# A change to a kernel

A Trainium2 kernel in raw Bass. Each change is traced through the code before it is run; then its result is given, and at the end why.

## The inputs

From the reference program:

~~~python
kernel_name = 'mk_dlrm_tower_d1_rec_r8_3c10ce'
~~~

The reference program's inputs, by name, type and shape:

~~~text
dense_ctx: float32 [2048, 16]
ids: int32 [2048, 39]
tbl_0: float32 [1000, 64]
tbl_1: float32 [12500, 64]
tbl_2: float32 [125000, 64]
tbl_3: float32 [12500, 64]
tbl_4: float32 [1000, 64]
tbl_5: float32 [1250, 64]
tbl_6: float32 [1250, 64]
tbl_7: float32 [125000, 64]
tbl_8: float32 [1250, 64]
tbl_9: float32 [12500, 64]
tbl_10: float32 [125000, 64]
tbl_11: float32 [1000, 64]
tbl_12: float32 [12500, 64]
tbl_13: float32 [12500, 64]
tbl_14: float32 [12500, 64]
tbl_15: float32 [1000, 64]
tbl_16: float32 [1250, 64]
tbl_17: float32 [1000, 64]
tbl_18: float32 [1000, 64]
tbl_19: float32 [12500, 64]
tbl_20: float32 [1000, 64]
tbl_21: float32 [1000, 64]
tbl_22: float32 [12500, 64]
tbl_23: float32 [1000, 64]
tbl_24: float32 [1000, 64]
tbl_25: float32 [1250, 64]
tbl_26: float32 [1000, 64]
tbl_27: float32 [1250, 64]
tbl_28: float32 [1000, 64]
tbl_29: float32 [1250, 64]
tbl_30: float32 [1000, 64]
tbl_31: float32 [1000, 64]
tbl_32: float32 [1000, 64]
tbl_33: float32 [1000, 64]
tbl_34: float32 [1250, 64]
tbl_35: float32 [1000, 64]
tbl_36: float32 [1000, 64]
tbl_37: float32 [1000, 64]
tbl_38: float32 [1000, 64]
W_top1: float32 [757, 512]
b_top1: float32 [512]
W_top2: float32 [512, 256]
b_top2: float32 [256]
W_top3: float32 [256, 1]
~~~

## The kernel

This version passes the check below. Parts that the changes do not touch are left out, as marked.

~~~python
import concourse.bass as bass
from concourse import mybir
from contextlib import ExitStack
VOCABS = [1000, 12500, 125000, 12500, 1000, 1250, 1250, 125000, 1250, 12500, 125000, 1000, 12500,
          12500, 12500, 1000, 1250, 1000, 1000, 12500, 1000, 1000, 12500, 1000, 1000, 1250, 1000,
          1250, 1000, 1250, 1000, 1000, 1000, 1000, 1250, 1000, 1000, 1000, 1000]
BATCH = 2048
DIM = 64
P = 128
NF = len(VOCABS)
NPAIR = NF * (NF - 1) // 2
NDENSE = 16
H1, H2 = 512, 256
R = 32
KINDS = [dict(vocab=1000, q=32, fpg=4), dict(vocab=1250, q=40, fpg=3)]
A_FIELDS = [f for f, v in enumerate(VOCABS) if v == 1000]
B_FIELDS = [f for f, v in enumerate(VOCABS) if v == 1250]
SMALL = A_FIELDS + B_FIELDS
NS = len(SMALL)
GROUPS = []
for fields, kind in ((A_FIELDS, KINDS[0]), (B_FIELDS, KINDS[1])):
    for first in range(0, len(fields), kind["fpg"]):
# ... lines 23 to 25 left out
NG = len(GROUPS)
NGA = sum(g[0] == 32 for g in GROUPS)
MEDIUM = [f for f, v in enumerate(VOCABS) if v == 12500]
MR, MQ = 100, 125
NM = 1
MPITCH = 128
DENSE_MEDIUM = MEDIUM[:NM]
GATHERED = MEDIUM[NM:] + [f for f, v in enumerate(VOCABS) if v == 125000]
NGAT = len(GATHERED)
ORDER = SMALL + DENSE_MEDIUM + GATHERED
NL = NS + NM
POS = {f: i for i, f in enumerate(ORDER)}
TILES = BATCH // P
CHUNK = 256
TPC = CHUNK // P
CHUNKS = BATCH // CHUNK
SLOTS = 2
RING = 4
KC = (NPAIR + NDENSE + P - 1) // P
LAST_PAIRS = NPAIR - (KC - 1) * P
LAST_K = LAST_PAIRS + NDENSE
PARTS = 3
QK = 64 + NS
SK = PARTS * NF
ROUND = 12582912.0
NCOL = NM * MR + NG * R
def tower(nc, ids_sample, ids_field, rows_a, rows_b, medium, gathered, dense_t, w1, b1, w2, b2, w3,
          c_field, c_part, c_pow2, c_onehot, c_select, c_ident, y_out):
    fp32, bf16, fp16 = mybir.dt.float32, mybir.dt.bfloat16, mybir.dt.float16
    fp32r, i32, u32 = mybir.dt.float32r, mybir.dt.int32, mybir.dt.uint32
    ALU = mybir.AluOpType
    ACT = mybir.ActivationFunctionType
    AX = mybir.AxisListType
    ctx = ExitStack()
    with ctx:
        def sb(name, shape, dt):
            return ctx.enter_context(nc.sbuf_tensor(name, shape, dt))
        def sem(name):
            return ctx.enter_context(nc.semaphore(name))
# ... lines 65 to 73 left out
        w1_raw = stage[:, 0:KC * H1].rearrange("p (c n) -> p c n", n=H1)
# ... lines 75 to 85 left out
        bits = sb("bits", [P, NS, 5], i32)
        mbits = sb("mbits", [P, NM, 7], i32)
        index = sb("index", [P, SLOTS, TPC, NGAT], i32)
        grows = sb("grows", [P, SLOTS, TPC, NGAT, DIM], fp32)
        s_raw = sb("s_raw", [P, TPC, NF], fp32)
# ... lines 91 to 93 left out
        rowv = sb("rowv", [P, 2, CHUNK], fp32)
# ... lines 95 to 100 left out
        w2_hi = sb("w2_hi", [P, H1 // P, H2], fp32r)
        w2_lo = sb("w2_lo", [P, H1 // P, H2], fp32r)
        w3_s = sb("w3_s", [P, H2 // P], fp32)
        b1_s = sb("b1_s", [P, H1 // P], fp32)
        b2_s = sb("b2_s", [P, H2 // P], fp32)
        h1_raw = sb("h1_raw", [P, H1 // P, CHUNK], fp32)
        h1_hi = sb("h1_hi", [P, H1 // P, CHUNK], fp32r)
        h1_lo = sb("h1_lo", [P, H1 // P, CHUNK], fp32r)
        h2_s = sb("h2_s", [P, H2 // P, CHUNK], fp32)
        y_s = sb("y_s", [1, CHUNK], fp32)
        ps = ctx.enter_context(nc.psum_tensor("ps", [P, 8, 512], fp32))
        X = [ps[:, 3 * i:3 * i + 3, :].rearrange("p b n -> p (b n)") for i in range(2)]
        B_H1, B_ROW, B_COL, B_H2 = 3, 5, 6, 7
        B_Y = B_H1
        def h1_ps(m):
            return ps[:, B_H1 + m // 2, m % 2 * CHUNK:(m % 2 + 1) * CHUNK]
        ld_ids = sem("ld_ids")
        ld_ids_s = sem("ld_ids_s")
        ld_field = sem("ld_field")
# ... lines 120 to 122 left out
        ld_select = sem("ld_select")
        ld_ident = sem("ld_ident")
        ld_rows = [sem(f"ld_rows{g}") for g in range(NG)]
        ld_middle = [sem(f"ld_middle{i}") for i in range(2)]
        ld_small_w = sem("ld_small_w")
        ld_w = sem("ld_w")
# ... lines 129 to 140 left out
        w_lo_ready = sem("w_lo_ready")
        looked_mm = sem("looked_mm")
        bits_ready = sem("bits_ready")
        small_step = sem("small_step")
        middle_step = sem("middle_step")
        picked = sem("picked")
        index_ready = sem("index_ready")
        gathered_in = [sem(f"gathered_in{s}") for s in range(SLOTS)]
        grows_used = [sem(f"grows_used{s}") for s in range(SLOTS)]
# ... lines 150 to 154 left out
        rowv_ready = sem("rowv_ready")
# ... lines 156 to 158 left out
        h1_ready = sem("h1_ready")
        h1_hi_ready = sem("h1_hi_ready")
        h1_lo_ready = sem("h1_lo_ready")
        h2_ready = sem("h2_ready")
        h2_relu = sem("h2_relu")
        y_ready = sem("y_ready")
        y_copied = sem("y_copied")
        y_stored = sem("y_stored")
        QB = BATCH // 512
        M1, M2 = H1 // P, H2 // P
        NZ = (KC + 1) // 2
        NSW = 4
        NW = 3
        block = ctx.enter_context(nc.Block())
        @block.sync
        def _(sp):
            nc.sync.sem_inc(y_stored, 16)
            sp.dma_start(ids_f, ids_field).then_inc(ld_ids, 16)
            sp.dma_start(field_c[:, :], c_field).then_inc(ld_field, 16)
            sp.dma_start(onehot_w[:, :, :], c_onehot).then_inc(ld_onehot, 16)
            sp.dma_start(part_c[:, :], c_part).then_inc(ld_part, 16)
            half = MR // 2 * DIM
            for m in range(NM):
                for i in range(2):
                    if m:
                        sp.wait_ge(middle_used, 2 * (m - 1) + i + 1)
                    sp.dma_start(stage[0:MQ, i * half:(i + 1) * half],
                                 medium[m, :, i * half:(i + 1) * half]).then_inc(ld_middle[i], 16)
            for g, (q, n, first, used) in enumerate(GROUPS):
                if g >= RING:
                    sp.wait_ge(rows_used, g - RING + 1)
                at = (first - len(A_FIELDS)) * q
                src = rows_a[g, :, :] if g < NGA else rows_b[at:at + used, :]
                sp.dma_start(rows[0:used, g % RING, :], src).then_inc(ld_rows[g], 16)
            sp.dma_start(ident[:, :], c_ident).then_inc(ld_ident, 16)
            sp.wait_ge(middle_used, 2 * NM)
            sp.dma_start(w1_raw[:, 0:KC - 1, :],
                         w1[0:(KC - 1) * P, :].rearrange("(c p) n -> p c n", p=P)).then_inc(ld_w, 16)
            sp.dma_start(w1_raw[0:LAST_K, KC - 1, :], w1[(KC - 1) * P:NPAIR + NDENSE, :]).then_inc(ld_w, 16)
            sp.dma_start(select_w[:, :, :], c_select).then_inc(ld_select, 16)
            sp.dma_start(w2_raw, w2.rearrange("(c p) n -> p c n", p=P)).then_inc(ld_w, 16)
            sp.dma_start(z_last[LAST_PAIRS:LAST_K, :], dense_t).then_inc(ld_small_w, 16)
            sp.dma_start(b1_s[:, :], b1).then_inc(ld_small_w, 16)
            sp.dma_start(b2_s[:, :], b2).then_inc(ld_small_w, 16)
            sp.dma_start(w3_s[:, :], w3).then_inc(ld_small_w, 16)
            with nc.sync.Fori(0, CHUNKS) as c:
                sp.wait_ge(y_copied, c + 2)
                sp.dma_start(y_out[:, bass.ds(c * CHUNK, CHUNK)], y_s[:, :]).then_inc(y_stored, 16)
            sp.wait_ge(y_stored, 16 * CHUNKS + 16)
        @block.gpsimd
        def _(pool):
            pool.wait_ge(ld_ids_s, 16)
            with nc.gpsimd.Fori(0, CHUNKS // SLOTS) as it:
                for s in range(SLOTS):
                    pool.wait_ge(grows_used[s], it + 1)
                    nc.gpsimd.tensor_copy(
                        index[:, s, :, :], ids_s[:, bass.ds(it * (SLOTS * TPC) + s * TPC, TPC), NL:NF]
                    ).then_inc(index_ready, 1)
                    pool.wait_ge(index_ready, s + 1)
                    for t in range(TPC):
                        for j in range(NGAT):
                            nc.gpsimd.indirect_dma_start(
                                out=grows[:, s, t, j, :], out_offset=None, in_=gathered[j],
                                in_offset=bass.IndirectOffsetOnAxis(ap=index[:, s, t, j:j + 1].bitcast(u32), axis=0),
                            ).then_inc(gathered_in[s], 16)
                nc.gpsimd.sem_clear(index_ready)
        @block.scalar
        def _(act):
            nc.scalar.sem_inc(hot_ready, 1)
            nc.scalar.sem_inc(y_copied, 1)
            act.dma_start(ids_s[:, :, :], ids_sample).then_inc(ld_ids_s, 16)
            act.dma_start(pow2[:, :], c_pow2).then_inc(ld_pow2, 16)
            act.wait_ge(ld_part, 16)
            with nc.scalar.Fori(0, QB) as b:
                for g, (q, n, first, used) in enumerate(GROUPS):
                    act.wait_ge(bcast_ready, b * NG + g + 1)
                    nc.scalar.activation(hot[0:used, g, bass.ds(b * 512, 512)], ps[0:used, g % 7, :], ACT.Relu,
                                         bias=part_c[0:used, 10:11] if g < NGA else part_c[0:used, 11:12]
                                         ).then_inc(hot_ready, 1)
            act.wait_ge(ld_w, 16 * NW)
            nc.scalar.activation(w1_hi[:, 0:KC - 1, :], w1_raw[:, 0:KC - 1, :], ACT.Copy)
            nc.scalar.activation(w1_hi[0:LAST_K, KC - 1, :], w1_raw[0:LAST_K, KC - 1, :], ACT.Copy)
            nc.scalar.activation(w2_hi[:, :, :], w2_raw, ACT.Copy).then_inc(w_hi_ready, 1)
            act.wait_ge(ld_small_w, 16 * NSW)
            def parts_by_field(c):
                act.wait_ge(st_ready, c + 1)
                nc.scalar.activation(s_parts[:, :], ps[0:SK, B_COL, 0:CHUNK], ACT.Copy).then_inc(parts_ready, 1)
            def row_factor(c, k):
                act.wait_ge(select_ready, c * NZ + k + 1)
                if k < NZ - 1:
                    nc.scalar.activation(rowv[:, :, :], ps[:, B_ROW, :].rearrange("p (a n) -> p a n", a=2),
                                         ACT.Copy).then_inc(rowv_ready, 1)
                else:
                    nc.scalar.activation(rowv[:, 0, :], ps[:, B_ROW, 0:CHUNK], ACT.Copy)
                    nc.scalar.activation(rowv[0:LAST_PAIRS, 1, :], ps[0:LAST_PAIRS, B_ROW, CHUNK:],
                                         ACT.Copy).then_inc(rowv_ready, 1)
                act.wait_ge(z_ready, c * NZ + k + 1)
                if k < NZ - 1:
                    nc.scalar.activation(z_hi[:, 2 * k:2 * k + 2, :], z_raw[:, :, :], ACT.Copy).then_inc(z_hi_ready, 1)
                else:
                    nc.scalar.activation(z_hi[:, KC - 2, :], z_raw[:, 0, :], ACT.Copy)
                    nc.scalar.activation(z_hi[0:LAST_K, KC - 1, :], z_last[:, bass.ds(c * CHUNK, CHUNK)],
                                         ACT.Copy).then_inc(z_hi_ready, 1)
            def layers(c, last):
                row_factor(c, 1)
                row_factor(c, 2)
                for pair in range(M1 // 2):
                    act.wait_ge(h1_ready, c * (M1 // 2) + pair + 1)
                    for m in (2 * pair, 2 * pair + 1):
                        nc.scalar.activation(h1_raw[:, m, :], h1_ps(m), ACT.Relu, bias=b1_s[:, m:m + 1])
                        ins = nc.scalar.activation(h1_hi[:, m, :], h1_ps(m), ACT.Relu, bias=b1_s[:, m:m + 1])
                    ins.then_inc(h1_hi_ready, 1)
                if not last:
                    parts_by_field(c + 1)
                    row_factor(c + 1, 0)
                act.wait_ge(h2_ready, c + 1)
                for m in range(M2):
                    nc.scalar.activation(h2_s[:, m, :], ps[:, B_H2, m * CHUNK:(m + 1) * CHUNK], ACT.Relu,
                                         bias=b2_s[:, m:m + 1]).then_inc(h2_relu, 1)
                act.wait_ge(y_ready, c + 1)
                act.wait_ge(y_stored, (c + 1) * 16)
                nc.scalar.activation(y_s[:, :], ps[0:1, B_Y, 0:CHUNK], ACT.Copy).then_inc(y_copied, 1)
            parts_by_field(0)
            row_factor(0, 0)
            with nc.scalar.Fori(0, CHUNKS - 1) as c:
                layers(c, False)
            layers(CHUNKS - 1, True)
        @block.vector
        def _(dve):
            chain = [0]
            def link(ins):
                chain[0] += 1
                ins.then_inc(prep, 1)
                dve.wait_ge(prep, chain[0])
            nc.vector.sem_inc(mhot_ready, 1)
# ... lines 294 to 319 left out
            def sum_group(g):
                used = GROUPS[g][3]
                dve.wait_ge(ld_rows[g], 16)
                nc.vector.tensor_reduce(sums[0:used, NM * MR + g * R:NM * MR + (g + 1) * R],
                                        rows[0:used, g % RING, :].rearrange("p (r d) -> p r d", d=DIM), AX.X,
                                        ALU.add).then_inc(rows_used, 1)
            def cut_sums(g0, g1, lo, fpg, mask):
                hi = NM * MR + g1 * R
                link(nc.vector.tensor_copy(sum_parts[:, 0, lo:hi], sums[:, lo:hi]))
                link(nc.vector.tensor_tensor(rest[:, lo:hi], sums[:, lo:hi], sum_parts[:, 0, lo:hi], ALU.subtract))
                link(nc.vector.tensor_copy(sum_parts[:, 1, lo:hi], rest[:, lo:hi]))
                link(nc.vector.tensor_tensor(sum_parts[:, 2, lo:hi], rest[:, lo:hi], sum_parts[:, 1, lo:hi],
                                             ALU.subtract))
                small = sum_parts[:, :, NM * MR:].rearrange("p a (g r) -> p a g r", r=R)
                for f in range(fpg):
                    ins = nc.vector.tensor_scalar(blocks[:, :, g0:g1, f * R:(f + 1) * R], small[:, :, g0:g1, :],
                                                  part_c[:, mask + f:mask + f + 1], None, ALU.mult)
                ins.then_inc(blocks_ready, 1)
            for g in range(NGA):
                sum_group(g)
            dve.wait_ge(rows_used, NGA)
            dve.wait_ge(middle_used, 2 * NM)
# ... lines 342 to 348 left out
                sum_group(g)
            dve.wait_ge(rows_used, NG)
            cut_sums(NGA, NG, NM * MR + NGA * R, 3, 5)
            dve.wait_ge(w_hi_ready, 1)
            nc.vector.tensor_tensor(w1_lo[:, 0:KC - 1, :], w1_raw[:, 0:KC - 1, :],
                                    w1_hi[:, 0:KC - 1, :].bitcast(fp32), ALU.subtract)
            nc.vector.tensor_tensor(w1_lo[0:LAST_K, KC - 1, :], w1_raw[0:LAST_K, KC - 1, :],
                                    w1_hi[0:LAST_K, KC - 1, :].bitcast(fp32), ALU.subtract)
            nc.vector.tensor_tensor(w2_lo[:, :, :], w2_raw, w2_hi[:, :, :].bitcast(fp32),
                                    ALU.subtract).then_inc(w_lo_ready, 1)
            dve.wait_ge(ld_pow2, 16)
            def pick(c, t, x):
                tile = c * TPC + t
                x_small = x[:, 0:NS * R].rearrange("p (f r) -> p f r", r=R)
                x_mid = x[:, NS * R:NS * R + NM * MPITCH].rearrange("p (m r) -> p m r", r=MPITCH)
                nc.vector.tensor_tensor(
                    bits[:, :, :],
                    ids_s[:, bass.ds(tile, 1), 0:NS].rearrange("p t f -> p (t f)").unsqueeze(2).broadcast_to([P, NS, 5]),
                    pow2[:, 0:5].unsqueeze(1).broadcast_to([P, NS, 5]), ALU.bitwise_and).then_inc(bits_ready, 1)
                dve.wait_ge(looked_mm, tile + 1)
                nc.vector.tensor_tensor(
                    mbits[:, :, :],
                    mlow[:, bass.ds(tile, 1), :].rearrange("p t m -> p (t m)").unsqueeze(2).broadcast_to([P, NM, 7]),
                    pow2[:, :].unsqueeze(1).broadcast_to([P, NM, 7]), ALU.bitwise_and).then_inc(bits_ready, 1)
                dve.wait_ge(bits_ready, 2)
                for step in range(7):
                    k = 64 >> step
                    n = min(k, MR - k)
                    if step > 0:
                        dve.wait_ge(middle_step, step)
                    nc.vector.copy_predicated(x_mid[:, :, 0:n], mbits[:, :, 6 - step:7 - step].broadcast_to([P, NM, n]),
                                              x_mid[:, :, k:k + n]).then_inc(middle_step, 1)
                    if step < 5:
                        k = 16 >> step
                        if step > 0:
                            dve.wait_ge(small_step, step)
                        nc.vector.copy_predicated(
                            x_small[:, :, 0:k], bits[:, :, 4 - step:5 - step].broadcast_to([P, NS, k]),
                            x_small[:, :, k:2 * k]).then_inc(small_step, 1)
                dve.wait_ge(small_step, 5)
                nc.vector.tensor_copy(s_raw[:, t, 0:NS], x_small[:, :, 0])
                dve.wait_ge(middle_step, 7)
                nc.vector.tensor_copy(s_raw[:, t, NS:NL], x_mid[:, :, 0]).then_inc(picked, 1)
                for step_sem in (bits_ready, small_step, middle_step):
                    nc.vector.sem_clear(step_sem)
            def sum_gathered(s, it):
                dve.wait_ge(gathered_in[s], (it + 1) * (16 * TPC * NGAT))
                nc.vector.tensor_reduce(s_raw[:, :, NL:NF], grows[:, s, :, :, :], AX.X,
                                        ALU.add).then_inc(grows_used[s], 1)
            def cut(c, s, it):
                dve.wait_ge(picked, (c + 1) * TPC)
                dve.wait_ge(grows_used[s], it + 2)
                first, second, third = (s_cut[:, :, a, :] for a in range(PARTS))
                nc.vector.tensor_copy(first, s_raw[:, :, :]).then_inc(cut_step, 1)
                dve.wait_ge(cut_step, c * 3 + 1)
                nc.vector.tensor_tensor(s_rest[:, :, :], s_raw[:, :, :], first, ALU.subtract).then_inc(cut_step, 1)
                dve.wait_ge(cut_step, c * 3 + 2)
                nc.vector.tensor_copy(second, s_rest[:, :, :]).then_inc(cut_step, 1)
                dve.wait_ge(cut_step, c * 3 + 3)
                nc.vector.tensor_tensor(third, s_rest[:, :, :], second, ALU.subtract).then_inc(cut_ready, 1)
            def products(c, k, first=False):
                if not first:
                    dve.wait_ge(z_lo_ready, c * NZ + k)
                dve.wait_ge(rowv_ready, c * NZ + k + 1)
                if k < NZ - 1:
                    nc.vector.tensor_tensor(z_raw[:, :, :], rowv[:, :, :],
                                            ps[:, B_COL, :].rearrange("p (a n) -> p a n", a=2),
                                            ALU.mult).then_inc(z_ready, 1)
                else:
                    nc.vector.tensor_tensor(z_raw[:, 0, :], rowv[:, 0, :], ps[:, B_COL, 0:CHUNK], ALU.mult)
                    nc.vector.tensor_tensor(z_last[0:LAST_PAIRS, bass.ds(c * CHUNK, CHUNK)], rowv[0:LAST_PAIRS, 1, :],
                                            ps[0:LAST_PAIRS, B_COL, CHUNK:], ALU.mult).then_inc(z_ready, 1)
                dve.wait_ge(z_hi_ready, c * NZ + k + 1)
                if k < NZ - 1:
                    nc.vector.tensor_tensor(z_lo[:, 2 * k:2 * k + 2, :], z_raw[:, :, :],
                                            z_hi[:, 2 * k:2 * k + 2, :].bitcast(fp32),
                                            ALU.subtract).then_inc(z_lo_ready, 1)
                else:
                    nc.vector.tensor_tensor(z_lo[:, KC - 2, :], z_raw[:, 0, :], z_hi[:, KC - 2, :].bitcast(fp32),
                                            ALU.subtract)
                    nc.vector.tensor_tensor(z_lo[0:LAST_K, KC - 1, :], z_last[:, bass.ds(c * CHUNK, CHUNK)],
                                            z_hi[0:LAST_K, KC - 1, :].bitcast(fp32),
                                            ALU.subtract).then_inc(z_lo_ready, 1)
            def hidden_rest(c):
                for pair in range(M1 // 2):
                    dve.wait_ge(h1_hi_ready, c * (M1 // 2) + pair + 1)
                    both = slice(2 * pair, 2 * pair + 2)
                    nc.vector.tensor_tensor(h1_lo[:, both, :], h1_raw[:, both, :], h1_hi[:, both, :].bitcast(fp32),
                                            ALU.subtract).then_inc(h1_lo_ready, 1)
            def step(c, s_next, it_next):
                last = s_next is None
                products(c, 1)
                if not last:
                    pick(c + 1, 0, X[0])
                products(c, 2)
                if not last:
                    pick(c + 1, 1, X[0])
                    sum_gathered(s_next, it_next)
                    cut(c + 1, s_next, it_next)
                hidden_rest(c)
                if not last:
                    products(c + 1, 0)
            sum_gathered(0, 0)
            pick(0, 0, X[0])
            pick(0, 1, X[1])
            cut(0, 0, 0)
            dve.wait_ge(ld_small_w, 16 * NSW)
            products(0, 0, first=True)
            with nc.vector.Fori(0, CHUNKS // SLOTS - 1) as it:
                for s in range(SLOTS):
                    step(it * SLOTS + s, (s + 1) % SLOTS, it + (s + 1) // SLOTS)
            step(CHUNKS - 2, SLOTS - 1, CHUNKS // SLOTS - 1)
            step(CHUNKS - 1, None, None)
        @block.tensor
        def _(pe):
            pe.wait_ge(ld_onehot, 16)
            pe.wait_ge(quot_ready, 1)
            with nc.tensor.Fori(0, QB) as b:
                for g, (q, n, first, used) in enumerate(GROUPS):
                    if g == 0:
                        pe.wait_ge(hot_ready, b * NG + 1)
                    elif g >= 7:
                        pe.wait_ge(hot_ready, b * NG + g - 5)
                    nc.tensor.matmul(ps[0:used, g % 7, :], onehot_w[:, g, 0:used], quot[:, bass.ds(b * 512, 512)],
                                     start=True, stop=True).then_inc(bcast_ready, 1)
            with nc.tensor.Fori(0, QB) as b:
                for m in range(NM):
# ... lines 476 to 480 left out
            def look_up_groups(c, t, x, g0, g1):
                at = (c * TPC + t) * P
                for g in range(g0, g1):
                    q, n, first, used = GROUPS[g]
                    for a in range(PARTS):
                        ins = nc.tensor.matmul(x[:, first * R:(first + n) * R], hot[0:used, g, bass.ds(at, P)],
                                               blocks[0:used, a, g, 0:n * R], start=a == 0, stop=a == PARTS - 1)
                return ins
            def look_up_middle(c, t, x):
                at = (c * TPC + t) * P
                for m in range(NM):
                    for a in range(PARTS):
                        nc.tensor.matmul(x[:, NS * R + m * MPITCH:NS * R + m * MPITCH + MR],
                                         hot[0:MQ, NG + m, bass.ds(at, P)],
                                         sum_parts[0:MQ, a, m * MR:(m + 1) * MR], start=a == 0, stop=a == PARTS - 1)
            def look_up(c, t):
                look_up_middle(c, t, X[0])
                look_up_groups(c, t, X[0], 0, NG).then_inc(looked_mm, 1)
            def transpose_sums(c):
                pe.wait_ge(cut_ready, c + 1)
                for t in range(TPC):
                    ins = nc.tensor.matmul(ps[0:SK, B_COL, t * P:(t + 1) * P],
                                           s_cut[:, t, :, :].rearrange("p a f -> p (a f)"), ident[:, :],
                                           start=True, stop=True)
                ins.then_inc(st_ready, 1)
            def select(c, k):
                if k == 0:
                    pe.wait_ge(parts_ready, c + 1)
                else:
                    pe.wait_ge(z_ready, c * NZ + k)
                for side, bank in ((0, B_ROW), (1, B_COL)):
                    for a in range(2):
                        kc = 2 * k + a
                        m = P if kc < KC - 1 else LAST_PAIRS
                        ins = nc.tensor.matmul(ps[0:m, bank, a * CHUNK:(a + 1) * CHUNK],
                                               select_w[:, side, kc * P:kc * P + m], s_parts[:, :],
                                               start=True, stop=True)
                ins.then_inc(select_ready, 1)
            def layer1(c, k):
                if k == 0:
                    pe.wait_ge(y_copied, c + 1)
                pe.wait_ge(z_lo_ready, c * NZ + k + 1)
                for kc in (2 * k, 2 * k + 1):
                    n = P if kc < KC - 1 else LAST_K
                    for m in range(M1):
                        to = slice(m * P, (m + 1) * P)
                        for i, (w, v) in enumerate(((w1_hi, z_hi), (w1_hi, z_lo), (w1_lo, z_hi))):
                            ins = nc.tensor.matmul(h1_ps(m), w[0:n, kc, to], v[0:n, kc, :],
                                                   start=kc == 0 and m % 2 == 0 and i == 0,
                                                   stop=kc == KC - 1 and i == 2, skip_group_check=True)
                        if kc == KC - 1 and m % 2:
                            ins.then_inc(h1_ready, 1)
            def layer2(c):
                for m in range(M2):
                    to = slice(m * P, (m + 1) * P)
                    for k in range(M1):
                        if m == 0 and k % 2 == 0:
                            pe.wait_ge(h1_lo_ready, c * (M1 // 2) + k // 2 + 1)
                        for i, (w, v) in enumerate(((w2_hi, h1_hi), (w2_hi, h1_lo), (w2_lo, h1_hi))):
                            ins = nc.tensor.matmul(ps[:, B_H2, m * CHUNK:(m + 1) * CHUNK], w[:, k, to], v[:, k, :],
                                                   start=k == 0 and i == 0, stop=k == M1 - 1 and i == 2)
                ins.then_inc(h2_ready, 1)
            def layer3(c):
                for k in range(M2):
                    pe.wait_ge(h2_relu, c * M2 + k + 1)
                    ins = nc.tensor.matmul(ps[0:1, B_Y, 0:CHUNK], w3_s[:, k:k + 1], h2_s[:, k, :],
                                           start=k == 0, stop=k == M2 - 1)
                ins.then_inc(y_ready, 1)
            def step(c, last):
                select(c, 1)
                if not last:
                    look_up(c + 1, 0)
                layer1(c, 0)
                if not last:
                    pe.wait_ge(picked, (c + 1) * TPC + 1)
                    look_up(c + 1, 1)
                select(c, 2)
                layer1(c, 1)
                layer1(c, 2)
                if not last:
                    transpose_sums(c + 1)
                    select(c + 1, 0)
                layer2(c)
                layer3(c)
            pe.wait_ge(blocks_ready, 1)
            for t in range(TPC):
                look_up_middle(0, t, X[t])
                look_up_groups(0, t, X[t], 0, NGA)
            pe.wait_ge(blocks_ready, 2)
            for t in range(TPC):
                look_up_groups(0, t, X[t], NGA, NG).then_inc(looked_mm, 1)
            pe.wait_ge(ld_ident, 16)
            transpose_sums(0)
            pe.wait_ge(ld_select, 16)
            select(0, 0)
            pe.wait_ge(w_lo_ready, 1)
            with nc.tensor.Fori(0, CHUNKS - 1) as c:
                step(c, False)
            step(CHUNKS - 1, True)
def kernel(**inputs):
    import numpy as np
    import ml_dtypes
# ... lines 583 to 585 left out
    arrays = {}
# ... lines 587 to 589 left out
    def filled(f, rows):
        table = np.asarray(inputs[f"tbl_{f}"])
        return np.concatenate([table, table[:rows - table.shape[0]]]).reshape(-1, R * DIM)
    arrays["rows_a"] = np.concatenate([filled(f, 32 * R) for f in A_FIELDS]).reshape(NGA, P, R * DIM)
    arrays["rows_b"] = np.concatenate([filled(f, 40 * R) for f in B_FIELDS])
    arrays["medium"] = np.stack([np.asarray(inputs[f"tbl_{f}"]).reshape(MQ, MR * DIM) for f in DENSE_MEDIUM])
    for j, f in enumerate(GATHERED):
        arrays[f"gathered_{j}"] = np.asarray(inputs[f"tbl_{f}"])
    arrays["dense_t"] = np.ascontiguousarray(np.asarray(inputs["dense_ctx"]).T)
    arrays["w1"] = np.asarray(inputs["W_top1"])
    arrays["b1"] = np.ascontiguousarray(np.asarray(inputs["b_top1"]).reshape(H1 // P, P).T)
    arrays["w2"] = np.asarray(inputs["W_top2"])
    arrays["b2"] = np.ascontiguousarray(np.asarray(inputs["b_top2"]).reshape(H2 // P, P).T)
    arrays["w3"] = np.ascontiguousarray(np.asarray(inputs["W_top3"]).reshape(H2 // P, P).T)
# ... lines 604 to 615 left out
    c_pow2 = np.tile(2 ** np.arange(7, dtype=np.int32), (P, 1)).astype(np.int32)
    c_onehot = np.zeros((QK, NG + NM, P), np.float16)
    for g, (q, n, first, used) in enumerate(GROUPS):
# ... lines 619 to 633 left out
    ap = {n: nc.dram_tensor(n, a.shape, mybir.dt.from_np(a.dtype), kind="ExternalInput").ap() for n, a in arrays.items()}
    y = nc.dram_tensor("y_out", (1, BATCH), mybir.dt.float32, kind="ExternalOutput").ap()
    tower(nc, ap["ids_sample"], ap["ids_field"], ap["rows_a"], ap["rows_b"], ap["medium"],
          [ap[f"gathered_{j}"] for j in range(NGAT)], ap["dense_t"], ap["w1"], ap["b1"], ap["w2"], ap["b2"],
          ap["w3"], ap["c_field"], ap["c_part"], ap["c_pow2"], ap["c_onehot"], ap["c_select"], ap["c_ident"], y)
    r = run_bass_kernel_spmd(nc, [arrays], core_ids=[0])
    return r.results[0]["y_out"].reshape(BATCH, 1)
~~~

## The check

Each version is built for the chip and then run in the instruction-level simulator with its race detector on. The run must end, and the outputs must be finite and agree with the reference within bounds. A version can fail by a data race, a semaphore race, a deadlock, NaN or inf, wrong values, a read of memory that it has not written, or a refusal by the build. The simulator fills memory that was never written with NaN and refuses most reads of bytes that still belong to an earlier tile.

## Change 1, to the kernel above

~~~diff
--- before.py
+++ after.py
@@ -43,13 +43,13 @@
 RING = 4
 KC = (NPAIR + NDENSE + P - 1) // P
 LAST_PAIRS = NPAIR - (KC - 1) * P
-LAST_K = LAST_PAIRS + NDENSE
+LAST_K = LAST_PAIRS + NDENSE + 1
 PARTS = 3
 QK = 64 + NS
 SK = PARTS * NF
 ROUND = 12582912.0
 NCOL = NM * MR + NG * R
-def tower(nc, ids_sample, ids_field, rows_a, rows_b, medium, gathered, dense_t, w1, b1, w2, b2, w3,
+def tower(nc, ids_sample, ids_field, rows_a, rows_b, medium, gathered, dense_t, w1, w2, b2, w3,
           c_field, c_part, c_pow2, c_onehot, c_select, c_ident, y_out):
     fp32, bf16, fp16 = mybir.dt.float32, mybir.dt.bfloat16, mybir.dt.float16
     fp32r, i32, u32 = mybir.dt.float32r, mybir.dt.int32, mybir.dt.uint32
@@ -101,9 +101,7 @@
         w2_hi = sb("w2_hi", [P, H1 // P, H2], fp32r)
         w2_lo = sb("w2_lo", [P, H1 // P, H2], fp32r)
         w3_s = sb("w3_s", [P, H2 // P], fp32)
-        b1_s = sb("b1_s", [P, H1 // P], fp32)
         b2_s = sb("b2_s", [P, H2 // P], fp32)
-        h1_raw = sb("h1_raw", [P, H1 // P, CHUNK], fp32)
         h1_hi = sb("h1_hi", [P, H1 // P, CHUNK], fp32r)
         h1_lo = sb("h1_lo", [P, H1 // P, CHUNK], fp32r)
         h2_s = sb("h2_s", [P, H2 // P, CHUNK], fp32)
@@ -111,9 +109,9 @@
         ps = ctx.enter_context(nc.psum_tensor("ps", [P, 8, 512], fp32))
         X = [ps[:, 3 * i:3 * i + 3, :].rearrange("p b n -> p (b n)") for i in range(2)]
         B_H1, B_ROW, B_COL, B_H2 = 3, 5, 6, 7
-        B_Y = B_H1
-        def h1_ps(m):
-            return ps[:, B_H1 + m // 2, m % 2 * CHUNK:(m % 2 + 1) * CHUNK]
+        B_Y = B_H2
+        def halves(bank):
+            return ps[:, bank, :].rearrange("p (a n) -> p a n", a=2)
         ld_ids = sem("ld_ids")
         ld_ids_s = sem("ld_ids_s")
         ld_field = sem("ld_field")
@@ -167,7 +165,7 @@
         QB = BATCH // 512
         M1, M2 = H1 // P, H2 // P
         NZ = (KC + 1) // 2
-        NSW = 4
+        NSW = 3
         NW = 3
         block = ctx.enter_context(nc.Block())
         @block.sync
@@ -194,11 +192,10 @@
             sp.wait_ge(middle_used, 2 * NM)
             sp.dma_start(w1_raw[:, 0:KC - 1, :],
                          w1[0:(KC - 1) * P, :].rearrange("(c p) n -> p c n", p=P)).then_inc(ld_w, 16)
-            sp.dma_start(w1_raw[0:LAST_K, KC - 1, :], w1[(KC - 1) * P:NPAIR + NDENSE, :]).then_inc(ld_w, 16)
+            sp.dma_start(w1_raw[0:LAST_K, KC - 1, :], w1[(KC - 1) * P:(KC - 1) * P + LAST_K, :]).then_inc(ld_w, 16)
             sp.dma_start(select_w[:, :, :], c_select).then_inc(ld_select, 16)
             sp.dma_start(w2_raw, w2.rearrange("(c p) n -> p c n", p=P)).then_inc(ld_w, 16)
             sp.dma_start(z_last[LAST_PAIRS:LAST_K, :], dense_t).then_inc(ld_small_w, 16)
-            sp.dma_start(b1_s[:, :], b1).then_inc(ld_small_w, 16)
             sp.dma_start(b2_s[:, :], b2).then_inc(ld_small_w, 16)
             sp.dma_start(w3_s[:, :], w3).then_inc(ld_small_w, 16)
             with nc.sync.Fori(0, CHUNKS) as c:
@@ -246,12 +243,12 @@
             def row_factor(c, k):
                 act.wait_ge(select_ready, c * NZ + k + 1)
                 if k < NZ - 1:
-                    nc.scalar.activation(rowv[:, :, :], ps[:, B_ROW, :].rearrange("p (a n) -> p a n", a=2),
-                                         ACT.Copy).then_inc(rowv_ready, 1)
+                    nc.scalar.activation(rowv[:, :, :], halves(B_ROW), ACT.Copy).then_inc(rowv_ready, 1)
                 else:
                     nc.scalar.activation(rowv[:, 0, :], ps[:, B_ROW, 0:CHUNK], ACT.Copy)
                     nc.scalar.activation(rowv[0:LAST_PAIRS, 1, :], ps[0:LAST_PAIRS, B_ROW, CHUNK:],
                                          ACT.Copy).then_inc(rowv_ready, 1)
+            def round_products(c, k):
                 act.wait_ge(z_ready, c * NZ + k + 1)
                 if k < NZ - 1:
                     nc.scalar.activation(z_hi[:, 2 * k:2 * k + 2, :], z_raw[:, :, :], ACT.Copy).then_inc(z_hi_ready, 1)
@@ -259,30 +256,40 @@
                     nc.scalar.activation(z_hi[:, KC - 2, :], z_raw[:, 0, :], ACT.Copy)
                     nc.scalar.activation(z_hi[0:LAST_K, KC - 1, :], z_last[:, bass.ds(c * CHUNK, CHUNK)],
                                          ACT.Copy).then_inc(z_hi_ready, 1)
-            def layers(c, last):
-                row_factor(c, 1)
-                row_factor(c, 2)
+            def hidden1(c):
                 for pair in range(M1 // 2):
                     act.wait_ge(h1_ready, c * (M1 // 2) + pair + 1)
-                    for m in (2 * pair, 2 * pair + 1):
-                        nc.scalar.activation(h1_raw[:, m, :], h1_ps(m), ACT.Relu, bias=b1_s[:, m:m + 1])
-                        ins = nc.scalar.activation(h1_hi[:, m, :], h1_ps(m), ACT.Relu, bias=b1_s[:, m:m + 1])
-                    ins.then_inc(h1_hi_ready, 1)
-                if not last:
-                    parts_by_field(c + 1)
-                    row_factor(c + 1, 0)
+                    nc.scalar.activation(h1_hi[:, 2 * pair:2 * pair + 2, :], halves(B_H1 + pair),
+                                         ACT.Relu).then_inc(h1_hi_ready, 1)
+            def hidden2(c):
                 act.wait_ge(h2_ready, c + 1)
                 for m in range(M2):
                     nc.scalar.activation(h2_s[:, m, :], ps[:, B_H2, m * CHUNK:(m + 1) * CHUNK], ACT.Relu,
                                          bias=b2_s[:, m:m + 1]).then_inc(h2_relu, 1)
+            def result(c):
                 act.wait_ge(y_ready, c + 1)
                 act.wait_ge(y_stored, (c + 1) * 16)
                 nc.scalar.activation(y_s[:, :], ps[0:1, B_Y, 0:CHUNK], ACT.Copy).then_inc(y_copied, 1)
-            parts_by_field(0)
-            row_factor(0, 0)
-            with nc.scalar.Fori(0, CHUNKS - 1) as c:
-                layers(c, False)
-            layers(CHUNKS - 1, True)
+            def step(c, first):
+                if not first:
+                    hidden1(c - 1)
+                parts_by_field(c)
+                row_factor(c, 0)
+                round_products(c, 0)
+                row_factor(c, 1)
+                if not first:
+                    hidden2(c - 1)
+                round_products(c, 1)
+                if not first:
+                    result(c - 1)
+                row_factor(c, 2)
+                round_products(c, 2)
+            step(0, True)
+            with nc.scalar.Fori(1, CHUNKS) as c:
+                step(c, False)
+            hidden1(CHUNKS - 1)
+            hidden2(CHUNKS - 1)
+            result(CHUNKS - 1)
         @block.vector
         def _(dve):
             chain = [0]
@@ -335,6 +342,10 @@
                     ins = nc.vector.tensor_scalar(blocks[:, :, g0:g1, f * R:(f + 1) * R], small[:, :, g0:g1, :],
                                                   part_c[:, mask + f:mask + f + 1], None, ALU.mult)
                 ins.then_inc(blocks_ready, 1)
+            def sum_gathered(s, it):
+                dve.wait_ge(gathered_in[s], (it + 1) * (16 * TPC * NGAT))
+                nc.vector.tensor_reduce(s_raw[:, :, NL:NF], grows[:, s, :, :, :], AX.X,
+                                        ALU.add).then_inc(grows_used[s], 1)
             for g in range(NGA):
                 sum_group(g)
             dve.wait_ge(rows_used, NGA)
@@ -349,6 +360,7 @@
                 sum_group(g)
             dve.wait_ge(rows_used, NG)
             cut_sums(NGA, NG, NM * MR + NGA * R, 3, 5)
+            sum_gathered(0, 0)
             dve.wait_ge(w_hi_ready, 1)
             nc.vector.tensor_tensor(w1_lo[:, 0:KC - 1, :], w1_raw[:, 0:KC - 1, :],
                                     w1_hi[:, 0:KC - 1, :].bitcast(fp32), ALU.subtract)
@@ -357,10 +369,8 @@
             nc.vector.tensor_tensor(w2_lo[:, :, :], w2_raw, w2_hi[:, :, :].bitcast(fp32),
                                     ALU.subtract).then_inc(w_lo_ready, 1)
             dve.wait_ge(ld_pow2, 16)
-            def pick(c, t, x):
+            def pick_bits(c, t):
                 tile = c * TPC + t
-                x_small = x[:, 0:NS * R].rearrange("p (f r) -> p f r", r=R)
-                x_mid = x[:, NS * R:NS * R + NM * MPITCH].rearrange("p (m r) -> p m r", r=MPITCH)
                 nc.vector.tensor_tensor(
                     bits[:, :, :],
                     ids_s[:, bass.ds(tile, 1), 0:NS].rearrange("p t f -> p (t f)").unsqueeze(2).broadcast_to([P, NS, 5]),
@@ -370,31 +380,34 @@
                     mbits[:, :, :],
                     mlow[:, bass.ds(tile, 1), :].rearrange("p t m -> p (t m)").unsqueeze(2).broadcast_to([P, NM, 7]),
                     pow2[:, :].unsqueeze(1).broadcast_to([P, NM, 7]), ALU.bitwise_and).then_inc(bits_ready, 1)
-                dve.wait_ge(bits_ready, 2)
-                for step in range(7):
-                    k = 64 >> step
+            def pick_levels(x, lo, hi):
+                x_small = x[:, 0:NS * R].rearrange("p (f r) -> p f r", r=R)
+                x_mid = x[:, NS * R:NS * R + NM * MPITCH].rearrange("p (m r) -> p m r", r=MPITCH)
+                for level in range(lo, hi):
+                    if level == 0:
+                        dve.wait_ge(bits_ready, 2)
+                    else:
+                        dve.wait_ge(middle_step, level)
+                    k = 64 >> level
                     n = min(k, MR - k)
-                    if step > 0:
-                        dve.wait_ge(middle_step, step)
-                    nc.vector.copy_predicated(x_mid[:, :, 0:n], mbits[:, :, 6 - step:7 - step].broadcast_to([P, NM, n]),
+                    nc.vector.copy_predicated(x_mid[:, :, 0:n], mbits[:, :, 6 - level:7 - level].broadcast_to([P, NM, n]),
                                               x_mid[:, :, k:k + n]).then_inc(middle_step, 1)
-                    if step < 5:
-                        k = 16 >> step
-                        if step > 0:
-                            dve.wait_ge(small_step, step)
+                    if level < 5:
+                        if level > 0:
+                            dve.wait_ge(small_step, level)
+                        k = 16 >> level
                         nc.vector.copy_predicated(
-                            x_small[:, :, 0:k], bits[:, :, 4 - step:5 - step].broadcast_to([P, NS, k]),
+                            x_small[:, :, 0:k], bits[:, :, 4 - level:5 - level].broadcast_to([P, NS, k]),
                             x_small[:, :, k:2 * k]).then_inc(small_step, 1)
+            def pick_out(t, x):
+                x_small = x[:, 0:NS * R].rearrange("p (f r) -> p f r", r=R)
+                x_mid = x[:, NS * R:NS * R + NM * MPITCH].rearrange("p (m r) -> p m r", r=MPITCH)
                 dve.wait_ge(small_step, 5)
                 nc.vector.tensor_copy(s_raw[:, t, 0:NS], x_small[:, :, 0])
                 dve.wait_ge(middle_step, 7)
                 nc.vector.tensor_copy(s_raw[:, t, NS:NL], x_mid[:, :, 0]).then_inc(picked, 1)
                 for step_sem in (bits_ready, small_step, middle_step):
                     nc.vector.sem_clear(step_sem)
-            def sum_gathered(s, it):
-                dve.wait_ge(gathered_in[s], (it + 1) * (16 * TPC * NGAT))
-                nc.vector.tensor_reduce(s_raw[:, :, NL:NF], grows[:, s, :, :, :], AX.X,
-                                        ALU.add).then_inc(grows_used[s], 1)
             def cut(c, s, it):
                 dve.wait_ge(picked, (c + 1) * TPC)
                 dve.wait_ge(grows_used[s], it + 2)
@@ -418,6 +431,7 @@
                     nc.vector.tensor_tensor(z_raw[:, 0, :], rowv[:, 0, :], ps[:, B_COL, 0:CHUNK], ALU.mult)
                     nc.vector.tensor_tensor(z_last[0:LAST_PAIRS, bass.ds(c * CHUNK, CHUNK)], rowv[0:LAST_PAIRS, 1, :],
                                             ps[0:LAST_PAIRS, B_COL, CHUNK:], ALU.mult).then_inc(z_ready, 1)
+            def products_rest(c, k):
                 dve.wait_ge(z_hi_ready, c * NZ + k + 1)
                 if k < NZ - 1:
                     nc.vector.tensor_tensor(z_lo[:, 2 * k:2 * k + 2, :], z_raw[:, :, :],
@@ -433,32 +447,49 @@
                 for pair in range(M1 // 2):
                     dve.wait_ge(h1_hi_ready, c * (M1 // 2) + pair + 1)
                     both = slice(2 * pair, 2 * pair + 2)
-                    nc.vector.tensor_tensor(h1_lo[:, both, :], h1_raw[:, both, :], h1_hi[:, both, :].bitcast(fp32),
-                                            ALU.subtract).then_inc(h1_lo_ready, 1)
-            def step(c, s_next, it_next):
+                    nc.vector.scalar_tensor_tensor(out=h1_lo[:, both, :], in0=halves(B_H1 + pair), scalar=0.0,
+                                                   in1=h1_hi[:, both, :].bitcast(fp32), op0=ALU.max,
+                                                   op1=ALU.subtract).then_inc(h1_lo_ready, 1)
+            def step(c, s_next, it_next, first=False):
                 last = s_next is None
+                if not first:
+                    hidden_rest(c - 1)
+                if not last:
+                    pick_bits(c + 1, 0)
+                    pick_levels(X[0], 0, 1)
+                products(c, 0, first)
+                if not last:
+                    pick_levels(X[0], 1, 3)
+                products_rest(c, 0)
+                if not last:
+                    pick_levels(X[0], 3, 7)
+                    pick_out(0, X[0])
                 products(c, 1)
-                if not last:
-                    pick(c + 1, 0, X[0])
+                products_rest(c, 1)
+                if not last:
+                    pick_bits(c + 1, 1)
+                    pick_levels(X[0], 0, 1)
                 products(c, 2)
                 if not last:
-                    pick(c + 1, 1, X[0])
+                    pick_levels(X[0], 1, 3)
+                products_rest(c, 2)
+                if not last:
+                    pick_levels(X[0], 3, 7)
+                    pick_out(1, X[0])
                     sum_gathered(s_next, it_next)
                     cut(c + 1, s_next, it_next)
-                hidden_rest(c)
-                if not last:
-                    products(c + 1, 0)
-            sum_gathered(0, 0)
-            pick(0, 0, X[0])
-            pick(0, 1, X[1])
+            for t in range(TPC):
+                pick_bits(0, t)
+                pick_levels(X[t], 0, 7)
+                pick_out(t, X[t])
             cut(0, 0, 0)
             dve.wait_ge(ld_small_w, 16 * NSW)
-            products(0, 0, first=True)
+            step(0, 1, 0, first=True)
             with nc.vector.Fori(0, CHUNKS // SLOTS - 1) as it:
-                for s in range(SLOTS):
-                    step(it * SLOTS + s, (s + 1) % SLOTS, it + (s + 1) // SLOTS)
-            step(CHUNKS - 2, SLOTS - 1, CHUNKS // SLOTS - 1)
+                step(it * SLOTS + 1, 0, it + 1)
+                step(it * SLOTS + 2, 1, it + 1)
             step(CHUNKS - 1, None, None)
+            hidden_rest(CHUNKS - 1)
         @block.tensor
         def _(pe):
             pe.wait_ge(ld_onehot, 16)
@@ -517,51 +548,59 @@
                                                start=True, stop=True)
                 ins.then_inc(select_ready, 1)
             def layer1(c, k):
-                if k == 0:
-                    pe.wait_ge(y_copied, c + 1)
                 pe.wait_ge(z_lo_ready, c * NZ + k + 1)
-                for kc in (2 * k, 2 * k + 1):
-                    n = P if kc < KC - 1 else LAST_K
-                    for m in range(M1):
-                        to = slice(m * P, (m + 1) * P)
+                for m in range(M1):
+                    to = slice(m * P, (m + 1) * P)
+                    for kc in (2 * k, 2 * k + 1):
+                        n = P if kc < KC - 1 else LAST_K
                         for i, (w, v) in enumerate(((w1_hi, z_hi), (w1_hi, z_lo), (w1_lo, z_hi))):
-                            ins = nc.tensor.matmul(h1_ps(m), w[0:n, kc, to], v[0:n, kc, :],
+                            ins = nc.tensor.matmul(ps[:, B_H1 + m // 2, m % 2 * CHUNK:(m % 2 + 1) * CHUNK],
+                                                   w[0:n, kc, to], v[0:n, kc, :],
                                                    start=kc == 0 and m % 2 == 0 and i == 0,
                                                    stop=kc == KC - 1 and i == 2, skip_group_check=True)
-                        if kc == KC - 1 and m % 2:
-                            ins.then_inc(h1_ready, 1)
+                    if k == NZ - 1 and m % 2:
+                        ins.then_inc(h1_ready, 1)
             def layer2(c):
-                for m in range(M2):
-                    to = slice(m * P, (m + 1) * P)
-                    for k in range(M1):
-                        if m == 0 and k % 2 == 0:
-                            pe.wait_ge(h1_lo_ready, c * (M1 // 2) + k // 2 + 1)
+                pe.wait_ge(y_copied, c + 1)
+                for k in range(M1):
+                    if k % 2 == 0:
+                        pe.wait_ge(h1_lo_ready, c * (M1 // 2) + k // 2 + 1)
+                    for m in range(M2):
+                        to = slice(m * P, (m + 1) * P)
                         for i, (w, v) in enumerate(((w2_hi, h1_hi), (w2_hi, h1_lo), (w2_lo, h1_hi))):
                             ins = nc.tensor.matmul(ps[:, B_H2, m * CHUNK:(m + 1) * CHUNK], w[:, k, to], v[:, k, :],
-                                                   start=k == 0 and i == 0, stop=k == M1 - 1 and i == 2)
+                                                   start=k == 0 and m == 0 and i == 0, stop=k == M1 - 1 and i == 2,
+                                                   skip_group_check=True)
                 ins.then_inc(h2_ready, 1)
             def layer3(c):
+                pe.wait_ge(h2_relu, c * M2 + M2)
                 for k in range(M2):
-                    pe.wait_ge(h2_relu, c * M2 + k + 1)
                     ins = nc.tensor.matmul(ps[0:1, B_Y, 0:CHUNK], w3_s[:, k:k + 1], h2_s[:, k, :],
                                            start=k == 0, stop=k == M2 - 1)
                 ins.then_inc(y_ready, 1)
-            def step(c, last):
+            def step(c, first, last):
+                if first:
+                    pe.wait_ge(ld_ident, 16)
+                transpose_sums(c)
+                if not last:
+                    look_up(c + 1, 0)
+                if first:
+                    pe.wait_ge(ld_select, 16)
+                select(c, 0)
+                if not first:
+                    layer2(c - 1)
                 select(c, 1)
-                if not last:
-                    look_up(c + 1, 0)
+                if first:
+                    pe.wait_ge(w_lo_ready, 1)
                 layer1(c, 0)
+                if not first:
+                    layer3(c - 1)
+                select(c, 2)
                 if not last:
                     pe.wait_ge(picked, (c + 1) * TPC + 1)
                     look_up(c + 1, 1)
-                select(c, 2)
                 layer1(c, 1)
                 layer1(c, 2)
-                if not last:
-                    transpose_sums(c + 1)
-                    select(c + 1, 0)
-                layer2(c)
-                layer3(c)
             pe.wait_ge(blocks_ready, 1)
             for t in range(TPC):
                 look_up_middle(0, t, X[t])
@@ -569,14 +608,12 @@
             pe.wait_ge(blocks_ready, 2)
             for t in range(TPC):
                 look_up_groups(0, t, X[t], NGA, NG).then_inc(looked_mm, 1)
-            pe.wait_ge(ld_ident, 16)
-            transpose_sums(0)
-            pe.wait_ge(ld_select, 16)
-            select(0, 0)
-            pe.wait_ge(w_lo_ready, 1)
-            with nc.tensor.Fori(0, CHUNKS - 1) as c:
-                step(c, False)
-            step(CHUNKS - 1, True)
+            step(0, True, False)
+            with nc.tensor.Fori(1, CHUNKS - 1) as c:
+                step(c, False, False)
+            step(CHUNKS - 1, False, True)
+            layer2(CHUNKS - 1)
+            layer3(CHUNKS - 1)
 def kernel(**inputs):
     import numpy as np
     import ml_dtypes
@@ -595,9 +632,8 @@
     arrays["medium"] = np.stack([np.asarray(inputs[f"tbl_{f}"]).reshape(MQ, MR * DIM) for f in DENSE_MEDIUM])
     for j, f in enumerate(GATHERED):
         arrays[f"gathered_{j}"] = np.asarray(inputs[f"tbl_{f}"])
-    arrays["dense_t"] = np.ascontiguousarray(np.asarray(inputs["dense_ctx"]).T)
-    arrays["w1"] = np.asarray(inputs["W_top1"])
-    arrays["b1"] = np.ascontiguousarray(np.asarray(inputs["b_top1"]).reshape(H1 // P, P).T)
+    arrays["dense_t"] = np.concatenate([np.asarray(inputs["dense_ctx"]).T, np.ones((1, BATCH), f32)])
+    arrays["w1"] = np.concatenate([np.asarray(inputs["W_top1"]), np.asarray(inputs["b_top1"]).reshape(1, H1)])
     arrays["w2"] = np.asarray(inputs["W_top2"])
     arrays["b2"] = np.ascontiguousarray(np.asarray(inputs["b_top2"]).reshape(H2 // P, P).T)
     arrays["w3"] = np.ascontiguousarray(np.asarray(inputs["W_top3"]).reshape(H2 // P, P).T)
@@ -634,7 +670,7 @@
     ap = {n: nc.dram_tensor(n, a.shape, mybir.dt.from_np(a.dtype), kind="ExternalInput").ap() for n, a in arrays.items()}
     y = nc.dram_tensor("y_out", (1, BATCH), mybir.dt.float32, kind="ExternalOutput").ap()
     tower(nc, ap["ids_sample"], ap["ids_field"], ap["rows_a"], ap["rows_b"], ap["medium"],
-          [ap[f"gathered_{j}"] for j in range(NGAT)], ap["dense_t"], ap["w1"], ap["b1"], ap["w2"], ap["b2"],
+          [ap[f"gathered_{j}"] for j in range(NGAT)], ap["dense_t"], ap["w1"], ap["w2"], ap["b2"],
           ap["w3"], ap["c_field"], ap["c_part"], ap["c_pow2"], ap["c_onehot"], ap["c_select"], ap["c_ident"], y)
     r = run_bass_kernel_spmd(nc, [arrays], core_ids=[0])
     return r.results[0]["y_out"].reshape(BATCH, 1)
~~~

### Trace

1. The hunks in order.
- `LAST_K` grows by 1; `b1` leaves the signature; `b1_s` and `h1_raw` go.
- `B_Y` moves from bank 3 to bank 7; `halves(bank)` replaces `h1_ps`.
- `NSW` 4 to 3; the last `w1` load takes `LAST_K` rows; the `b1` load goes.
- ACT: `row_factor` is split off from `round_products`; `hidden1`, `hidden2`, `result` run one chunk late.
- DVE: `sum_gathered(0, 0)` is hoisted; `pick` is cut into bits, levels, out; `products` loses its rest half; `hidden_rest` reads PSUM; steps are renumbered.
- PE: `layer1` runs m outside kc, `layer2` k outside m; waits on `y_copied` and `h2_relu` move; the step order is new.
- Host: `dense_t` gains a row of ones, `w1` a bias row.

2. Constants. `NF` = 39, `NPAIR` = 741, `KC` = 6, `NZ` = 3, `LAST_PAIRS` = 101, `LAST_K` = 118. The new `w1` has 757 + 1 = 758 rows, and 640 + 118 = 758. `z_last[101:118]` is 17 rows, matching 16 dense rows plus ones. The allocation of `z_last` is left out, but `z_last[:, ...]` is copied to `z_hi[0:LAST_K]`, so its height follows `LAST_K`. The product for the ones row is bias_hi·1 + bias_hi·0 + bias_lo·1, which is the bias. `f32` on the host side has its definition in left-out lines, if anywhere; it is not judged.

3. Small loads. `ld_small_w` now receives dense, b2, w3: 48 = 16·3. ACT and DVE both wait for 48 before the first read of `z_last`. PE reads `w3_s` after `h2_relu`, which follows ACT's wait.

4. Banks. `NS` = 28, so X uses 896 + 128 = 1024 columns: X[0] is banks 0 and 1, X[1] banks 3 and 4. Rows are bank 5, columns 6, layer 2 and y bank 7.

5. Does the new `layer1` order break the accumulate bits? At k=0, m=0, kc=0, i=0 `start` clears bank 3; m=1 has no start, finds columns 256:512 clear and overwrites. m=2 does the same for bank 4. No later trip has start. The Trainium skill (PSUM) describes exactly this idiom of one `first_mm` per bank with disjoint columns. At k=2 the increments of `h1_ready` come after kc=5 for m=1 and m=3, so bank 3 is complete when ACT reads it, while PE writes bank 4.

6. `layer2`: k=0, m=0 starts bank 7; m=1 overwrites columns 256:512; k=1..3 accumulate. `ins` ends at k=3, m=1. `layer3` restarts bank 7 at partition 0: could ACT still be reading h2? `pe.wait_ge(h2_relu, c * M2 + M2)` needs both reads finished. The next `layer2(c)` could overwrite y: `pe.wait_ge(y_copied, c + 1)` needs the initial 1 plus c results, thus result(c-1). Closed.

7. Can `layer1(c, 0)` overwrite banks 3 and 4 while `hidden_rest(c - 1)` reads them? PE passes `layer2(c - 1)` first, with `h1_lo_ready` at 2c. That increment sits on the DVE read itself, and it follows `h1_hi_ready` from the ACT read. ACT and DVE never share a bank here, since DVE waits per pair. For c=0, X[1] in these banks was picked before `cut_ready` = 1, which `transpose_sums(0)` awaits.

8. The operand form in `hidden_rest`: `scalar_tensor_tensor` has one PSUM input, one SBUF input, an immediate 0.0 and an SBUF output. The skill's limit of one PSUM tensor input is kept. It computes max(x, 0) − h1_hi, the old value with bias already in x. ACT's Relu without a bias argument relies on a default of zero, a small builder risk.

9. Banks 5 and 6. `select(c,1)` waits `z_ready` 3c+1; the product waited `rowv_ready`, so both reads are over. `select(c,0)` waits `parts_ready`, and PE passed `z_lo_ready` 3c in the prior step. `transpose_sums(c)` waits `cut_ready` c+1, and DVE issues that cut after `products(c-1,2)`. DVE waits on `z_hi_ready` in between, which itself follows that `z_ready`.

10. SBUF reuse. `rowv`: `round_products(c,k)` waits `z_ready` before the next `row_factor`. `z_raw`: `products` waits `z_lo_ready` 3c+k, and the rest had waited for `z_hi_ready`. `z_hi` and `s_parts` of chunk c are written after `hidden1(c-1)`, which waits for `h1_ready` 2c, the last matmul of `layer1(c-1,2)`. `z_lo` follows `hidden_rest(c-1)` with the same chain. `h1_hi` for c-1 is written after the `h1_ready` increments inside `layer1(c-1,2)`, which PE runs after `layer2(c-2)`. `h2_s` follows `h2_ready`, after `layer3` of the chunk before. `s_cut` for c+1 is written after rowv of chunk c, hence after its transposes.

11. The split pick. Level 0 waits `bits_ready` 2; level 1 waits middle 1 and small 1; level 3 after the break waits 3 and 3; level 6 waits middle 6. `pick_out` waits small 5 and middle 7 before the clears; only DVE increments, waits on and clears these. With c=0, `pick_bits(1, 0)` waits `looked_mm` 3, given by `look_up(1, 0)`; `look_up(1, 1)` waits `picked` 3 and gives 4, as `pick_bits(1, 1)` needs. X[0] is refilled for chunk c+1 only after `cut_ready`, which follows both picks of chunk c.

12. Deadlock, middle trip c=3. PE: transpose (cut 4), look_up(4,0), select(3,0) needs ACT parts after hidden1(2), which has `h1_ready` 6. layer2(2) needs `y_copied` 3: initial, results 0 and 1, done. DVE's hidden_rest(2) precedes everything. select(3,1) needs `z_ready` 10; layer1(3,0) needs `z_lo_ready` 10, whose ACT rounding precedes row_factor(3,1). layer3(2) needs hidden2(2), which stands behind row_factor(3,1) and its wait for `select_ready` 11, already issued by select(3,1). select(3,2) needs `z_ready` 11; look_up(4,1) needs `picked` 9. layer1(3,1) needs round_products(3,1), before result(2). result(2) needs `y_ready` 3 and `y_stored` 48: initial 16 plus stores 0 and 1. row_factor(3,2) follows with select already done, and DVE's pick_bits(4,1) has `looked_mm` 10. No cycle.

13. Ends. DVE: step 0 prepares chunk 1 (slot 1, trip 0); it=0..2 run steps 1..6 preparing 2..7; step 7 prepares none, then `hidden_rest(7)`. PE: 0, loop 1..6, 7, then layers 2 and 3. ACT: 0, loop 1..7, then the tail. The sync store waits for c+2 up to 9 = 1 + 8 results. Counts agree.

14. Hoisted `sum_gathered(0, 0)` waits `gathered_in[0]` at 320, supplied by the pool queue from `ids_s` and the initial `grows_used` increment. That increment is in left-out lines; the vector lines between old and new positions are printed and do not contain it. It writes only `s_raw[:, :, NL:NF]`, apart from the picks' columns; `cut` waits `grows_used[0]` at 2.

15. Weighing: no race, cycle or wrong index appears. The riskiest new access is the DVE read of banks 3 and 4 in `hidden_rest`; `pe.wait_ge(h1_lo_ready, ...)` in `layer2(c - 1)`, placed before `layer1(c, 0)`, closes it. The forecast is a pass, with residual risk in the unseen allocations and builder defaults.

Verdict before the run: it passes the check (chance of passing: 88 in 100).

### Result

The version passed the check.

## Why change 1 passed

A near version deadlocked:

~~~text
DeadlockException: Deadlock detected!
simulate(): machine quiescent with 42 timeline(s) still parked — deadlock:
  core 0 I-1736: parked on SemWait { wait: SyncWait { sync_type: semaphore, id: 154, ant_name: Some("h1_lo_ready"), wait_mode: sem_ge_imm, wait_value: Some(15), wait_reg: None }, receive_overhead_ns: 29 }
  core 0 I-1754: parked on Dev
~~~

From that version to this one:

~~~diff
--- before.py
+++ after.py
@@ -490,4 +490,5 @@
                 step(it * SLOTS + 2, 1, it + 1)
             step(CHUNKS - 1, None, None)
+            hidden_rest(CHUNKS - 1)
         @block.tensor
         def _(pe):
~~~

The change moves `hidden_rest` one chunk late. On the vector queue, `step(c, ...)` now runs `hidden_rest(c - 1)`, and `step(0, 1, 0, first=True)` skips it. Steps 1 to 7 therefore cover chunks 0 to 6, two increments of `h1_lo_ready` each, 14 in all. Near its end the tensor queue runs `layer2(CHUNKS - 1)`, whose wait `h1_lo_ready, c * (M1 // 2) + k // 2 + 1` asks for 15 at k=0 and 16 at k=2. Only the tail line `hidden_rest(CHUNKS - 1)` after `step(CHUNKS - 1, None, None)` supplies those two.

The near version lacks exactly that line. Its message shows I-1736 parked on `h1_lo_ready` with `wait_value: Some(15)`, one above the 14 that the steps give. The instruction is likely the k=0 wait of the last `layer2`; the message does not name the queue. The rule comes from the code: every absolute wait value must be reached by increments that are actually issued.

The delayed work also fits elsewhere. `layer2(c - 1)` waits for `h1_lo_ready` 2c before `layer1(c, 0)` overwrites banks 3 and 4, and `y_copied` at c + 1 guards bank 7 before the next `layer2`.

The trace in hindsight. The forecast was right. Step 13 decided it: it follows the vector queue to the tail `hidden_rest(7)` and the tensor queue to its last layers. It did not write out the 14 + 2 = 16 increments against waits 15 and 16, but its order is correct. Step 12's middle trip recounts correctly, and step 7's value 2c does too.

The height of `z_last` in step 2 was inferred, `f32` was left unjudged there, and the initial increment of `grows_used` in step 14 rests on left-out lines. The pass settles those in the simulator, along with step 8's doubt about Relu without a bias argument. The chip was not run.

To carry over. When a stage is moved one loop trip late across several engine queues, total the increments of each semaphore over prologue, loop and tail, and compare them with the last wait value on every consuming queue.
